# Rebalancing the opening phase across ScalarE, VectorE and GpSimd, and rotating the LoRA loop on VectorE

A Trainium2 kernel in raw Bass, reviewed for correctness before it was run.

## The reference

~~~python
import numpy as np
import jax
import jax.numpy as jnp
def _softmax(x, axis=-1):
    return jax.nn.softmax(x, axis=axis)
def _gelu(x):
    return jax.nn.gelu(x, approximate=True)
def _silu(x):
    return jax.nn.silu(x)
def _sigmoid(x):
    return jax.nn.sigmoid(x)
def _layernorm(x, axis=-1, eps=1e-05):
    m = jnp.mean(x, axis=axis, keepdims=True)
    v = jnp.var(x, axis=axis, keepdims=True)
    return (x - m) / jnp.sqrt(v + eps)
def _scatter_add(tgt, idx, src, axis=0):
    return tgt.at[idx].add(src)
def _segment_sum(src, seg, n):
    return jax.ops.segment_sum(src, seg, n)
kernel_name = 'mk_cond_resid_d2_seqx_r4_9cbcfe'
def setup_inputs(seed: int=0):
    np.random.seed(seed)
    _w = jnp.asarray
    def _rec_inputs():
        import jax
        import jax.numpy as jnp
        _rk = jax.random.key(seed)
        x = -0.0003929 + 0.9999 * jax.random.normal(jax.random.fold_in(_rk, 1), (32, 64, 1024), jnp.float32)
        _lenS = 64 - jax.random.randint(jax.random.fold_in(_rk, 7), (32,), 0, max(1, 64 // 4) + 1, jnp.int32)
        _lenS2 = 64 - jax.random.randint(jax.random.fold_in(_rk, 8), (32,), 0, max(1, 64 // 4) + 1, jnp.int32)
        itok_B_78_3631 = jax.random.randint(jax.random.fold_in(_rk, 11), (32,), 78, 908, jnp.int32)
        itok_B_0_23 = jax.random.randint(jax.random.fold_in(_rk, 12), (32,), 0, 24, jnp.int32)
        return (x, itok_B_78_3631, itok_B_0_23)
    x, itok_B_78_3631, itok_B_0_23 = _rec_inputs()
    def _L0_cond_setup():
        import math
        import jax, jax.numpy as jnp
        import numpy as np
        B, H, N, L = (16, 64, 64, 1024)
        DT_MIN, DT_MAX = (0.001, 0.1)
        def _get_kernel(log_dt, C, log_A_real, A_imag, length):
            dt = jnp.exp(log_dt)
            Cc = C[..., 0] + 1j * C[..., 1]
            A = -jnp.exp(log_A_real) + 1j * A_imag
            dtA = A * dt[:, None]
            Ct = Cc * (jnp.exp(dtA) - 1.0) / A
            P = dtA[:, :, None] * jnp.arange(length, dtype=jnp.float32)
            K = 2.0 * jnp.einsum('hn,hnl->hl', Ct, jnp.exp(P)).real
            return K
        key = jax.random.key(seed)
        ks = jax.random.split(key, 5)
        u = jax.random.normal(ks[0], (B, H, L), dtype=jnp.float32)
        log_dt = jax.random.uniform(ks[1], (H,), dtype=jnp.float32) * (math.log(DT_MAX) - math.log(DT_MIN)) + math.log(DT_MIN)
        C = jax.random.normal(ks[2], (H, N, 2), dtype=jnp.float32)
        log_A_real = jnp.log(0.5 * jnp.ones((H, N), dtype=jnp.float32))
        A_imag = math.pi * jnp.broadcast_to(jnp.arange(N, dtype=jnp.float32), (H, N))
        D = jax.random.normal(ks[3], (H,), dtype=jnp.float32)
        length = jax.random.randint(ks[4], (B,), 1, L + 1, dtype=jnp.int32)
        return {'u': u, 'log_dt': log_dt, 'C': C, 'log_A_real': log_A_real, 'A_imag': A_imag, 'D': D, 'length': length}
    _L0_cond_all = _L0_cond_setup()
    _L0_cond_in = {k: v for k, v in _L0_cond_all.items() if k in ('log_dt', 'C', 'log_A_real', 'A_imag', 'D')}
    del _L0_cond_all
    def _L1_cond_setup():
        import jax, jax.numpy as jnp
        import numpy as np
        R = 16
        ALPHA = 32
        SCALING = ALPHA / R
        SLOTS = 32
        IN_F = 1024
        OUT_F = 1024
        B, T = (8, 256)
        key = jax.random.key(seed)
        k1, k2, k3, k4, k5, k6 = jax.random.split(key, 6)
        x = jax.random.normal(k1, (B, T, IN_F), dtype=jnp.float32)
        adapter_mapping = jax.random.randint(k2, (B,), 0, SLOTS, dtype=jnp.int32)
        W = jax.random.normal(k3, (OUT_F, IN_F), dtype=jnp.float32) * 0.02
        b = jax.random.normal(k4, (OUT_F,), dtype=jnp.float32) * 0.02
        lora_As = jax.random.normal(k5, (SLOTS, IN_F, R), dtype=jnp.float32) * 0.02
        lora_Bs = jax.random.normal(k6, (SLOTS, R, OUT_F), dtype=jnp.float32) * 0.02
        return {'x': x, 'adapter_mapping': adapter_mapping, 'W': W, 'b': b, 'lora_As': lora_As, 'lora_Bs': lora_Bs}
    _L1_cond_all = _L1_cond_setup()
    _L1_cond_in = {k: v for k, v in _L1_cond_all.items() if k in ('W', 'b', 'lora_As', 'lora_Bs')}
    del _L1_cond_all
    return {'x': x, 'itok_B_78_3631': itok_B_78_3631, 'itok_B_0_23': itok_B_0_23, 'L0_cond_log_dt': _L0_cond_in['log_dt'], 'L0_cond_C': _L0_cond_in['C'], 'L0_cond_log_A_real': _L0_cond_in['log_A_real'], 'L0_cond_A_imag': _L0_cond_in['A_imag'], 'L0_cond_D': _L0_cond_in['D'], 'L1_cond_W': _L1_cond_in['W'], 'L1_cond_b': _L1_cond_in['b'], 'L1_cond_lora_As': _L1_cond_in['lora_As'], 'L1_cond_lora_Bs': _L1_cond_in['lora_Bs']}
def reference(x, itok_B_78_3631, itok_B_0_23, L0_cond_log_dt, L0_cond_C, L0_cond_log_A_real, L0_cond_A_imag, L0_cond_D, L1_cond_W, L1_cond_b, L1_cond_lora_As, L1_cond_lora_Bs):
    import jax
    import jax.numpy as jnp
    def _L0_cond_ref(u, log_dt, C, log_A_real, A_imag, D, length):
        import math
        import jax, jax.numpy as jnp
        import numpy as np
        B, H, N, L = (16, 64, 64, 1024)
        DT_MIN, DT_MAX = (0.001, 0.1)
        def _get_kernel(log_dt, C, log_A_real, A_imag, length):
            dt = jnp.exp(log_dt)
            Cc = C[..., 0] + 1j * C[..., 1]
            A = -jnp.exp(log_A_real) + 1j * A_imag
            dtA = A * dt[:, None]
            Ct = Cc * (jnp.exp(dtA) - 1.0) / A
            P = dtA[:, :, None] * jnp.arange(length, dtype=jnp.float32)
            K = 2.0 * jnp.einsum('hn,hnl->hl', Ct, jnp.exp(P)).real
            return K
        Bq, Hq, Lq = u.shape
        K = _get_kernel(log_dt, C, log_A_real, A_imag, Lq)
        n = 2 * Lq
        kf = jnp.fft.rfft(K, n=n)
        uf = jnp.fft.rfft(u, n=n)
        y = jnp.fft.irfft(uf * kf[None], n=n)[..., :Lq]
        y = y + u * D[:, None]
        mask = (jnp.arange(Lq)[None, :] < length[:, None]).astype(u.dtype)
        return y * mask[:, None, :]
    def _L1_cond_ref(x, adapter_mapping, W, b, lora_As, lora_Bs):
        import jax, jax.numpy as jnp
        import numpy as np
        R = 16
        ALPHA = 32
        SCALING = ALPHA / R
        SLOTS = 32
        IN_F = 1024
        OUT_F = 1024
        B, T = (8, 256)
        base_out = jnp.einsum('bti,oi->bto', x, W) + b
        A = lora_As[adapter_mapping]
        Bm = lora_Bs[adapter_mapping]
        lora_h = jnp.einsum('bti,bir->btr', x, A)
        lora_out = jnp.einsum('btr,bro->bto', lora_h, Bm)
        return base_out + lora_out * SCALING
    x = x + _L0_cond_ref(x, L0_cond_log_dt, L0_cond_C, L0_cond_log_A_real, L0_cond_A_imag, L0_cond_D, itok_B_78_3631)
    x = x + _L1_cond_ref(x, itok_B_0_23, L1_cond_W, L1_cond_b, L1_cond_lora_As, L1_cond_lora_Bs)
    return x
_drawn_inputs = setup_inputs
def setup_inputs(seed=0):
    import zlib
    import numpy as np
    out = dict(_drawn_inputs(seed))
    spreads = {'L0_cond_log_A_real': (-0.6931471824645996, 0.2)}
    factors = {'L1_cond_b': 5.485}
    for name, (base, spread) in spreads.items():
        noise = np.random.default_rng([zlib.crc32(name.encode()), seed]).standard_normal(out[name].shape)
        drawn = base * np.exp(spread * noise) if base else spread * noise
        out[name] = jnp.asarray(drawn.astype(out[name].dtype))
    for name, factor in factors.items():
        out[name] = (out[name] * factor).astype(out[name].dtype)
    return out
~~~

## The kernel before

This version passed the check below.

Parts that the change does not touch are left out, as marked.

~~~python
from contextlib import ExitStack
import concourse.bass as bass
from concourse import mybir
ALU = mybir.AluOpType
ACT = mybir.ActivationFunctionType
AX_X = mybir.AxisListType.X
F32 = mybir.dt.float32
F32R = mybir.dt.float32r
I32 = mybir.dt.int32
P = 128
B, H, L = 32, 64, 1024
N = 64
Q = 128
ND = L // Q
G = 8
NG = H // G
R = 16
SLOTS = 32
NT = B // 2
WARM = 16
PI = 3.141592653589793
TWO_PI = 6.2831850
ROUND = 12582912.0
# ... lines 24 to 26 left out
NJ = Q + 1
MA, MB = 8, 16
# ... lines 29 to 48 left out
def conv_then_lora(nc, xT, xB, par, dvec, lens, slots, wT, bias2, loraA, loraB, consts, out):
    kpad = nc.dram_tensor("kpad", [2, G, 2 * Q], F32, kind="Internal").ap()
    with ExitStack() as ctx:
        def sb(name, shape, dt=F32, stack=ctx):
            return stack.enter_context(nc.sbuf_tensor(name, shape, dt))
        def sem(name):
            return ctx.enter_context(nc.semaphore(name))
# ... lines 56 to 93 left out
        KB = 3 * 32 + 2
# ... lines 95 to 103 left out
        bias_t = sb("bias_t", [KB, L], stack=two)
        zt = sb("zt", [P, ND, 2, H], stack=two)
        xs_hi, xs_lo = [], []
        for u in range(2):
            xs_hi.append(sb(f"xs_hi{u}", [P, ND, P], F32R, stack=two))
            xs_lo.append(sb(f"xs_lo{u}", [P, ND, P], F32R, stack=two))
        res = [sb(f"res{u}", [P, L], stack=two) for u in range(2)]
        two.close()
        psU = ctx.enter_context(nc.psum_tensor("psU", [P, G, 256], F32))
        psY = ctx.enter_context(nc.psum_tensor("psY", [P, 2, 512], F32))
        psV = ctx.enter_context(nc.psum_tensor("psV", [P, 2, 512], F32))
        in_par = sem("in_par")
        in_small = sem("in_small")
        in_x = [sem(f"in_x{u}") for u in range(2)]
        in_w = sem("in_w")
        zeros_made = sem("zeros_made")
        zeros_stored = sem("zeros_stored")
        k_stored = sem("k_stored")
        hankel_in = sem("hankel_in")
        flipped = sem("flipped")
        toep_ready = sem("toep_ready")
        dve_step = sem("dve_step")
        rates_ready = sem("rates_ready")
        act_param = sem("act_param")
        freq_ready = sem("freq_ready")
        lam_args = sem("lam_args")
        lam_ready = sem("lam_ready")
        turn_ready = sem("turn_ready")
        whole_ready = sem("whole_ready")
        frac_ready = sem("frac_ready")
        sin_ready = sem("sin_ready")
        modes_ready = sem("modes_ready")
        mag_ready = sem("mag_ready")
        coef_ready = sem("coef_ready")
        rot_ready = sem("rot_ready")
        exps_ready = sem("exps_ready")
        fwd_ready = sem("fwd_ready")
        v_made = sem("v_made")
        v_ready = sem("v_ready")
        u_ready = sem("u_ready")
        kcol_ready = sem("kcol_ready")
        k_turned = sem("k_turned")
        krow_ready = sem("krow_ready")
        scan_step = sem("scan_step")
        crossed = sem("crossed")
        u_copied = sem("u_copied")
        pool_step = sem("pool_step")
        two_c = sem("two_c")
        y_ready = sem("y_ready")
        y_taken = sem("y_taken")
        mask_ready = sem("mask_ready")
        w_eye = sem("w_eye")
        w_hi_ready = sem("w_hi_ready")
        w_lo_ready = sem("w_lo_ready")
        in_a = [sem(f"in_a{u}") for u in range(2)]
        in_b = [sem(f"in_b{u}") for u in range(2)]
        in_bias = sem("in_bias")
# ... lines 161 to 176 left out
        STEPS = 5 * (ND - 2)
        HELPED = ND - 2
        CG = 4
        HS = CG + 4
        EARLY = H - G
        YQ = G // 2
        def scan_base(q):
            return 0 if isinstance(q, int) and q == 0 else q * STEPS - HELPED
        def scan_end(q):
            return scan_base(q) + STEPS - (HELPED if isinstance(q, int) and q in (0, NG - 1) else 0)
        def wait_layer1(eng):
            eng.wait_ge(y_taken, 2 + NG * YQ)
        def fraction(eng, q):
            eng.wait_ge(whole_ready, q + 1)
            eng.tensor_tensor(phase[:], turn[:], phase[:], ALU.subtract).then_inc(frac_ready, 1)
        def powers(eng, q, half):
            eng.wait_ge(sin_ready, q + 1)
            eng.wait_ge(mag_ready, q + 2)
            if not (isinstance(q, int) and q == 0):
                eng.wait_ge(v_made, q * 2 - 2 + half + 1)
                eng.wait_ge(fwd_ready, q * 2 - 2 + half + 1)
            rows = slice(4 * half, 4 * half + 4)
            eng.tensor_tensor(exps_rev[:, rows, :], phase[:, rows, :], mag[:, rows, :],
                              ALU.mult).then_inc(exps_ready, 1)
        def rotation(eng, q):
            if not (isinstance(q, int) and q == 0):
                eng.wait_ge(v_made, q * 2)
            else:
                eng.wait_ge(coef_ready, 4)
            eng.tensor_tensor(rot[:].rearrange("p c a n -> p (c a) n"),
                               cst[:, C_M2:C_M2 + N].unsqueeze(1).to_broadcast([P, 2 * G, N]),
                               coef[:, bass.ds(q * G, G), :].rearrange("p c a -> p (c a)").unsqueeze(2)
                               .to_broadcast([P, 2 * G, N]), ALU.mult).then_inc(rot_ready, 1)
        block = ctx.enter_context(nc.Block())
        @block.sync
        def _(sp):
# ... lines 213 to 224 left out
            sp.dma_start(prm, par).then_inc(in_par, 16)
            sp.dma_start(len_sb[:], lens).then_inc(in_small, 16)
            sp.dma_start(d_sb[:], dvec).then_inc(in_small, 16)
            sp.dma_start(slot_ids[:], slots).then_inc(in_small, 16)
            load_x(0, 0)
            sp.wait_ge(zeros_made, 1)
# ... lines 231 to 257 left out
            for u in range(2):
                load_xt(u, u)
                load_ab(u, u)
            sp.wait_ge(rot_ready, NG + 1)
            sp.wait_ge(u_ready, 2 * NG)
            sp.wait_ge(kcol_ready, NG)
            sp.dma_start(bias[3 * 32:KB, :], bias2).then_inc(in_bias, 16)
            def tile(t, u, last=False):
# ... lines 266 to 271 left out
                for half in range(2):
                    sp.wait_ge(out_taken, t * 2 + 4 + half + 1)
                    cols = slice(512 * half, 512 * half + 512)
                    sp.dma_start(out[bass.ds(t * P, P), cols], res[u][:, cols]).then_inc(out_stored[u], 16)
            with sp.Fori(0, NT // 2 - 1) as i:
                for u in range(2):
                    tile(i * 2 + u, u)
            for u in range(2):
                tile(NT - 2 + u, u, last=True)
            for u in range(2):
                sp.wait_ge(out_stored[u], 32 * (NT // 2 + 1))
        @block.tensor
        def _(pe):
            def make_v(q):
                pe.wait_ge(rot_ready, q + 1)
                for half in range(2):
                    pe.wait_ge(exps_ready, q * 2 + half + 1)
                    if not isinstance(q, int):
                        pe.wait_ge(toep_ready, q * 2 - 2 + half + 1)
                    elif q == 1:
# ... lines 292 to 299 left out
            def inject(q, u, i):
                pe.wait_ge(in_x[u], i * 16 + 16)
                for half in range(2):
                    pe.wait_ge(v_ready, q * 2 + half + 1)
                    if not (isinstance(q, int) and q == 0):
                        pe.wait_ge(u_copied, q * 2 - 2 + half + 1)
                    for k in range(4):
# ... lines 307 to 311 left out
            def turn_k(q):
                pe.wait_ge(kcol_ready, q + 1)
                if isinstance(q, int) and q == 1:
                    pe.wait_ge(toep_ready, 1)
                pe.matmul(psV[0:G, 0, 0:Q], kcol[:], cst[:, C_REV:C_REV + Q],
                          start=True, stop=True).then_inc(k_turned, 1)
            def flip(q):
                pe.wait_ge(hankel_in, q * 16 + 16)
                for half in range(2):
                    if isinstance(q, int) and q == 0:
                        pe.wait_ge(v_ready, 2 + half + 1)
                    pe.matmul(psV[:, half, :], cst[:, C_REV:C_REV + Q],
                              hank[:, 4 * half:4 * half + 4, :].rearrange("p c j -> p (c j)"),
                              start=True, stop=True).then_inc(flipped, 1)
            def outputs(g, u):
                for r in range(YQ):
# ... lines 328 to 341 left out
                    mm.then_inc(y_ready, 1)
            pe.wait_ge(in_small, 64)
            pe.wait_ge(lam_args, 1)
            for _ in range(WARM):
# ... lines 346 to 364 left out
            def tile(t, u):
                acc = psU[:, 4 * u:4 * u + 4, :].rearrange("p a f -> p (a f)")
                pe.wait_ge(xs_lo_ready, t + 1)
                pe.wait_ge(a_ready, t + 1)
                for c in range(ND):
                    k = c % CG
                    mm = pe.matmul(psY[32 * k:32 * k + 2 * R, u, 0:P], a_f[u][:, c, :],
                                   xt[u][:, c, :, :].rearrange("p b h -> p (b h)"),
                                   start=(c < CG), stop=(c >= ND - CG))
                mm.then_inc(h_ready, 1)
                pe.wait_ge(w_lo_ready, NG)
                pe.wait_ge(out_taken, t * 2 + 2)
                for half in range(2):
                    cols = slice(512 * half, 512 * half + 512)
                    for c in range(ND):
                        for v, w in ((xs_hi, w_hi), (xs_hi, w_lo), (xs_lo, w_hi)):
                            pe.matmul(acc[:, cols], v[u][:, c, :], w[:, c, cols],
                                      start=(c == 0 and w is w_hi and v is xs_hi), stop=False)
                    if half == 0:
                        pe.wait_ge(h_step, t * HS + HS)
                        pe.wait_ge(b_ready, t + 1)
                    pe.matmul(acc[:, cols], h_stk[u][:, :], b_stk[u][:, cols],
                              start=False, stop=True).then_inc(out_ready, 1)
            with pe.Fori(0, NT // 2) as i:
                for u in range(2):
                    tile(i * 2 + u, u)
        @block.scalar
        def _(act):
            def turns(q, part=range(G)):
                act.wait_ge(frac_ready, q)
                for c in part:
                    a = act.activation(turn[:, c, :], cst[:, C_J:C_J + NJ], ACT.Identity,
                                       bias=cst[:, C_OFF:C_OFF + 1], scale=freq[:, bass.ds(q * G + c, 1)])
                if c == G - 1:
                    a.then_inc(turn_ready, 1)
            def sines(q):
                act.wait_ge(frac_ready, q + 1)
                act.activation(phase[:], phase[:], ACT.Sin, scale=TWO_PI).then_inc(sin_ready, 1)
            def forward(q, u):
                for half in range(2):
                    act.wait_ge(exps_ready, q * 2 + half + 1)
                    if half == 0 and not isinstance(q, int):
                        act.wait_ge(y_ready, q * YQ - YQ)
                    rows = slice(4 * half, 4 * half + 4)
                    act.activation(exps[u][:, rows, :], exps_rev[:, rows, Q - 1::-1],
                                   ACT.Copy).then_inc(fwd_ready, 1)
            def copy_v(q):
                for half in range(2):
                    act.wait_ge(v_made, q * 2 + half + 1)
                    if not (isinstance(q, int) and q == 0):
                        act.wait_ge(u_ready, q * 2 - 2 + half + 1)
                        act.wait_ge(kcol_ready, q)
                    act.activation(vin[:, 4 * half:4 * half + 4, :].rearrange("p c s -> p (c s)"),
                                   psV[:, half, :], ACT.Copy).then_inc(v_ready, 1)
            def copy_u(q, u):
                for half in range(2):
                    act.wait_ge(u_ready, q * 2 + half + 1)
                    if half == 0 and not isinstance(q, int):
                        act.wait_ge(y_ready, q * YQ - YQ)
                    rows = slice(4 * half, 4 * half + 4)
                    act.activation(st[u][:, rows, :, :].rearrange("p c d b -> p c (d b)"),
                                   psU[:, rows, 0:(ND - 1) * B], ACT.Copy).then_inc(u_copied, 1)
            def k_rows(q):
                act.wait_ge(k_turned, q + 1)
                if not (isinstance(q, int) and q == 0):
                    act.wait_ge(k_stored, q * 16)
                act.activation(krow[:, 1:Q], psV[0:G, 0, 1:Q], ACT.Copy).then_inc(krow_ready, 1)
                act.activation(krow[:, 0:1], psV[0:G, 0, 0:1], ACT.Identity,
                               bias=d_sb[:, bass.ds(q, 1)]).then_inc(krow_ready, 1)
            def copy_toep(q, u, half):
                act.wait_ge(flipped, q * 2 + half + 1)
                if half == 0 and not (isinstance(q, int) and q < 2):
                    act.wait_ge(y_ready, q * YQ - YQ)
                act.activation(toep[u][:, 4 * half:4 * half + 4, :].rearrange("p c j -> p (c j)"),
                               psV[:, half, :], ACT.Copy).then_inc(toep_ready, 1)
            def split_w(g):
                act.wait_ge(w_eye, g + 1)
                act.activation(w_hi[:, bass.ds(g, 1), :], w_raw[:, bass.ds(g, 1), :],
                               ACT.Copy).then_inc(w_hi_ready, 1)
            def take_y(g, r):
                act.wait_ge(y_ready, g * YQ + r + 1)
                act.activation(x[:, bass.ds(g * G + 2 * r, 2), :],
                               psY[:, r % 2, :].rearrange("p (a f) -> p a f", a=2), ACT.Copy).then_inc(y_taken, 1)
            act.dma_start(cst[:], consts).then_inc(in_small, 16)
            tmp = st[1][:].rearrange("p g d b -> p (g d b)")
            act.wait_ge(rates_ready, 2)
            act.activation(tmp[:, 4 * H:5 * H], tmp[:, 2 * H:3 * H], ACT.Tanh, scale=0.5).then_inc(act_param, 1)
            act.activation(tmp[:, 5 * H:6 * H], tmp[:, 2 * H:3 * H], ACT.Exp, scale=float(Q)).then_inc(act_param, 1)
            act.wait_ge(lam_args, 1)
            act.activation(modes[:, 0:H, :], modes[:, 0:H, :], ACT.Exp).then_inc(modes_ready, 1)
            act.wait_ge(lam_args, 2)
            act.activation(tmp[:, 8 * H:12 * H], tmp[:, 8 * H:12 * H], ACT.Sin, scale=TWO_PI).then_inc(act_param, 1)
            sines(0)
            turns(1)
            forward(0, 0)
            copy_v(0)
            sines(1)
            copy_u(0, 0)
            k_rows(0)
            sines(2)
            forward(1, 1)
            copy_v(1)
            copy_u(1, 1)
            for half in range(2):
                copy_toep(0, 0, half)
            with act.Fori(0, 3) as i:
                for u in range(2):
                    g = i * 2 + u
                    k_rows(g + 1)
                    split_w(g)
                    turns(g + 3, range(0, 1))
                    take_y(g, 0)
                    turns(g + 3, range(1, 4))
                    take_y(g, 1)
                    turns(g + 3, range(4, 7))
                    take_y(g, 2)
                    turns(g + 3, range(7, 8))
                    take_y(g, 3)
                    for half in range(2):
# ... lines 484 to 522 left out
            split_first(slice(EARLY, H), 2)
            with act.Fori(0, NT // 2 - 1) as i:
                for u in range(2):
                    t = i * 2 + u
                    split_x(t + 1, 1 - u)
                    gather_a(t + 1, 1 - u, i + u)
                    take(t, u, i)
            split_x(NT - 1, 1)
            gather_a(NT - 1, 1, NT // 2 - 1)
            take(NT - 2, 0, NT // 2 - 1)
            take(NT - 1, 1, NT // 2 - 1)
        @block.vector
        def _(dve):
            count = [0]
            def step(ins):
                mark(ins)
                dve.wait_ge(dve_step, count[0])
            def mark(ins):
                count[0] += 1
                ins.then_inc(dve_step, 1)
            tmp = st[1][:].rearrange("p g d b -> p (g d b)")
            def col(k, n=1):
                return tmp[:, k * H:(k + n) * H]
            def whole(q):
                dve.wait_ge(turn_ready, q + 1)
                if not (isinstance(q, int) and q == 0):
                    dve.wait_ge(exps_ready, q * 2)
                dve.tensor_scalar(phase[:], turn[:], ROUND, -ROUND, ALU.add, ALU.add).then_inc(whole_ready, 1)
            def sum_k(q):
                dve.wait_ge(v_ready, q * 2 + 2)
                if not (isinstance(q, int) and q == 0):
                    dve.wait_ge(k_turned, q)
                dve.tensor_reduce(kcol[:], vin[:, :, 0:N], AX_X, ALU.add).then_inc(kcol_ready, 1)
            def scan(q, u, fillers, helped=False):
                base = scan_base(q)
                size = 4 if helped else 5
                fillers = list(fillers)
                def fill():
                    piece = fillers.pop(0) if fillers else None
                    if piece:
                        piece[0](*piece[1:])
# ... lines 564 to 566 left out
                dve.wait_ge(u_copied, q * 2 + 2)
                if not (isinstance(q, int) and q == 0):
                    dve.wait_ge(scan_step, base)
                for d in range(1, ND - 1):
                    done = base + size * (d - 1)
                    if d > 1:
                        fill()
                        dve.wait_ge(scan_step, done)
                    dve.tensor_tensor(sa[:], s[:, :, d - 1, :], own, ALU.mult).then_inc(scan_step, 1)
                    dve.tensor_tensor(sx[0:N], s[N:P, :, d - 1, :], cross[N:P], ALU.mult).then_inc(scan_step, 1)
                    if not helped:
                        dve.tensor_tensor(sx[N:P], s[0:N, :, d - 1, :], cross[0:N], ALU.mult).then_inc(scan_step, 1)
                    dve.wait_ge(scan_step, done + 1)
                    dve.tensor_tensor(s[:, :, d, :], s[:, :, d, :], sa[:], ALU.add).then_inc(scan_step, 1)
                    fill()
                    dve.wait_ge(scan_step, done + size - 1)
                    if helped:
                        dve.wait_ge(crossed, (HELPED if q else 0) + d)
                    dve.tensor_tensor(s[:, :, d, :], s[:, :, d, :], sx[:], ALU.add).then_inc(scan_step, 1)
                while fillers:
# ... lines 587 to 603 left out
            step(dve.tensor_scalar(q2_, r2, 1.0 / 5040, 1.0 / 720, ALU.mult, ALU.add))
            step(dve.tensor_tensor(q2_, q2_, r2, ALU.mult))
            for c in (1.0 / 120, 1.0 / 24, 1.0 / 6, 0.5, 1.0):
                step(dve.scalar_tensor_tensor(q2_, q2_, c, r2, ALU.add, ALU.mult))
            step(dve.scalar_tensor_tensor(col(0, 2), q2_, 1.0, p2, ALU.add, ALU.mult))
            dve.tensor_tensor(theta, aim, dt, ALU.mult).then_inc(rates_ready, 1)
            dve.scalar_tensor_tensor(decay, ea, -1.0, dt, ALU.mult, ALU.mult).then_inc(rates_ready, 1)
            dve.wait_ge(rates_ready, 2)
            dve.tensor_scalar(freq[:, 0:H], theta, 1.0 / (2 * PI), None, ALU.mult).then_inc(freq_ready, 1)
            dve.tensor_scalar(are, ea, -1.0, None, ALU.mult).then_inc(freq_ready, 1)
            dve.wait_ge(in_small, 64)
            jm = cst[:, C_EXP:C_EXP + MA + MB].unsqueeze(1).to_broadcast([P, H, MA + MB])
            dve.tensor_tensor(modes[:, 0:H, :], decay.unsqueeze(2).to_broadcast([P, H, MA + MB]), jm,
                              ALU.mult).then_inc(lam_args, 1)
            dve.wait_ge(freq_ready, 2)
            f = freq[:, 0:H]
            mark(dve.tensor_scalar(args[:, 0:H], f, float(Q), 0.25, ALU.mult, ALU.add))
            mark(dve.tensor_scalar(args[:, H:2 * H], f, float(Q), cst[:, C_OFFX:C_OFFX + 1], ALU.mult, ALU.add))
            step(dve.tensor_copy(args[:, 2 * H:3 * H], f))
            wh = col(12, 3)
            step(dve.tensor_scalar(wh, args[:, 0:3 * H], ROUND, -ROUND, ALU.add, ALU.add))
            step(dve.tensor_tensor(args[:, 0:3 * H], args[:, 0:3 * H], wh, ALU.subtract))
            dve.tensor_scalar(args[:, 3 * H:4 * H], args[:, 2 * H:3 * H], 0.5, None, ALU.mult).then_inc(lam_args, 1)
            om, em1 = col(15), col(16)
            dve.wait_ge(act_param, 1)
            step(dve.tensor_scalar(om, tanh, -1.0, 1.0, ALU.mult, ALU.add))
            step(dve.reciprocal(om, om))
            step(dve.scalar_tensor_tensor(em1, tanh, 2.0, om, ALU.mult, ALU.mult))
            whole(0)
            fraction(dve, 0)
            den, wr, wi = col(22), col(24), col(26)
            dve.wait_ge(two_c, 3)
            step(dve.reciprocal(den, den))
            mark(dve.scalar_tensor_tensor(wr, wr, 2.0, den, ALU.mult, ALU.mult))
            mark(dve.scalar_tensor_tensor(wi, wi, 2.0, den, ALU.mult, ALU.mult))
            s_own, s_cross, s_th, s_half = (args[:, k * H:(k + 1) * H] for k in range(4))
            sq, cosm, nr, ni, m1, m2, m3, m4 = (col(k) for k in (20, 21, 12, 13, 14, 15, 17, 18))
            dve.wait_ge(act_param, 3)
            mark(dve.tensor_tensor(sq, s_half, s_half, ALU.mult))
            step(dve.scalar_tensor_tensor(ni, em1, 1.0, s_th, ALU.add, ALU.mult))
            step(dve.tensor_scalar(cosm, sq, -2.0, 1.0, ALU.mult, ALU.add))
            step(dve.tensor_tensor(cosm, em1, cosm, ALU.mult))
            step(dve.scalar_tensor_tensor(nr, sq, -2.0, cosm, ALU.mult, ALU.add))
            mark(dve.tensor_tensor(m1, nr, wr, ALU.mult))
            mark(dve.tensor_tensor(m2, ni, wi, ALU.mult))
            mark(dve.tensor_tensor(m3, nr, wi, ALU.mult))
            step(dve.tensor_tensor(m4, ni, wr, ALU.mult))
            dve.tensor_tensor(coef[0:N, 0:H, 0], m1[0:N, :], m2[0:N, :], ALU.subtract).then_inc(coef_ready, 1)
            dve.tensor_tensor(coef[0:N, 0:H, 1], m3[0:N, :], m4[0:N, :], ALU.add).then_inc(coef_ready, 1)
            dve.tensor_tensor(coef[N:P, 0:H, 0], m3[N:P, :], m4[N:P, :], ALU.add).then_inc(coef_ready, 1)
            dve.tensor_tensor(coef[N:P, 0:H, 1], m2[N:P, :], m1[N:P, :], ALU.subtract).then_inc(coef_ready, 1)
            rotation(dve, 0)
            whole(1)
            fraction(dve, 1)
            dve.tensor_tensor(lam_own[:], s_own, eq, ALU.mult).then_inc(lam_ready, 1)
            dve.tensor_tensor(lam_cross[:], s_cross, eq, ALU.mult).then_inc(lam_ready, 1)
            dve.tensor_tensor(mask[:], cst[:, C_LPOS:C_LPOS + ND].unsqueeze(2).to_broadcast([P, ND, B]),
                              len_sb[:].unsqueeze(1).to_broadcast([P, ND, B]), ALU.is_lt).then_inc(mask_ready, 1)
            powers(dve, 1, 0)
            powers(dve, 1, 1)
            sum_k(0)
            whole(2)
            fraction(dve, 2)
            dve.wait_ge(lam_ready, 2)
            scan(0, 0, [None, None, None, None, None, (sum_k, 1)], helped=True)
            with dve.Fori(0, 3) as i:
                for u in range(2):
                    g = i * 2 + u
                    scan(g + 1, 1 - u, [None] * 5 + [(whole, g + 3)])
                    sum_k(g + 2)
            scan(7, 1, [], helped=True)
            def x1_early(rows, n, taken):
                dve.wait_ge(y_taken, taken)
                z = x[:].rearrange("p h (d b) -> p d b h", b=B)[:, :, 0:2, rows]
                m = mask[:, :, 0:2].unsqueeze(3).to_broadcast([P, ND, 2, rows.stop - rows.start])
                dve.tensor_tensor(zt[:, :, :, rows], z, m, ALU.mult).then_inc(first_masked, 1)
                dve.wait_ge(in_xt[0], 16)
                dve.wait_ge(first_masked, n)
                dve.tensor_tensor(xt[0][:, :, :, rows], xt[0][:, :, :, rows], zt[:, :, :, rows],
                                  ALU.add).then_inc(x1_first, 1)
            def low_early(rows, n, last=False):
                dve.wait_ge(first_hi, n)
                ins = dve.tensor_tensor(xs_lo[0][:].rearrange("p d (b h) -> p d b h", b=2)[:, :, :, rows],
                                        xt[0][:, :, :, rows],
                                        xs_hi[0][:].bitcast(F32).rearrange("p d (b h) -> p d b h", b=2)[:, :, :, rows],
                                        ALU.subtract)
                if last:
                    ins.then_inc(xs_lo_ready, 1)
            def make_x1(t, u, i):
                z = x[:].rearrange("p h (d b) -> p d b h", b=B)[:, :, bass.ds(t * 2, 2), :]
# ... lines 694 to 706 left out
            def stack_b(t, u, i):
# ... lines 708 to 712 left out
                dve.tensor_tensor(b_stk[u][64:96, :], b_raw[u][:], b_stk[u][0:32, :].bitcast(F32),
                                  ALU.subtract).then_inc(b_ready, 1)
            def stack_h(t, u):
                dve.wait_ge(h_ready, t + 1)
                own = cst[0:2 * R, C_BM:C_BM + P]
                h = h_sum[:]
                dve.tensor_copy(h, psY[0:32, u, 0:P]).then_inc(h_step, 1)
                for k in range(1, CG):
                    dve.wait_ge(h_step, t * HS + k)
                    dve.tensor_tensor(h, psY[32 * k:32 * k + 32, u, 0:P], h, ALU.add).then_inc(h_step, 1)
                dve.wait_ge(h_step, t * HS + CG)
                dve.tensor_tensor(h_f32[:], h, own, ALU.mult).then_inc(h_step, 1)
                dve.tensor_tensor(h_stk[u][0:32, :], h, own, ALU.mult).then_inc(h_step, 1)
                dve.tensor_tensor(h_stk[u][64:96, :], h, own, ALU.mult).then_inc(h_step, 1)
                dve.wait_ge(h_step, t * HS + CG + 3)
                dve.tensor_tensor(h_stk[u][32:64, :], h_f32[:], h_stk[u][0:32, :].bitcast(F32),
                                  ALU.subtract).then_inc(h_step, 1)
            x1_early(slice(0, EARLY), 1, 2 + (NG - 1) * YQ)
            for u in range(2):
                mark(dve.memset(h_stk[u][3 * 32:KB, :].bitcast(F32), 1.0))
            dve.wait_ge(in_bias, 16)
            rows = slice(3 * 32, KB)
            hi = b_stk[0][rows, :]
            dve.wait_ge(flipped, 2 * NG)
            step(dve.tensor_copy(hi, bias[rows, :]))
            step(dve.tensor_scalar(bias_t[rows, :], hi.bitcast(F32), cst[rows, C_SEL:C_SEL + 1], None, ALU.mult))
            step(dve.scalar_tensor_tensor(hi, bias[rows, :], cst[rows, C_SEL + 1:C_SEL + 2], bias_t[rows, :],
                                          ALU.mult, ALU.add))
            step(dve.tensor_copy(b_stk[1][rows, :], hi.bitcast(F32)))
            low_early(slice(0, EARLY), 1)
            x1_early(slice(EARLY, H), 2, 2 + NG * YQ)
            low_early(slice(EARLY, H), 2, last=True)
            stack_b(0, 0, 0)
            make_x1(1, 1, 0)
            with dve.Fori(0, NT // 2 - 1) as i:
                for u in range(2):
                    t = i * 2 + u
                    stack_h(t, u)
                    low_x(t + 1, 1 - u)
                    stack_b(t + 1, 1 - u, i + u)
                    make_x1(t + 2, u, i + 1)
            stack_h(NT - 2, 0)
            low_x(NT - 1, 1)
            stack_b(NT - 1, 1, NT // 2 - 1)
            stack_h(NT - 1, 1)
        @block.gpsimd
        def _(pool):
            def magnitude(q):
                if not (isinstance(q, int) and q == 0):
                    pool.wait_ge(exps_ready, q * 2)
                else:
                    pool.wait_ge(modes_ready, 1)
                t = modes[:, bass.ds(q * G, G), :]
                pool.tensor_tensor(mag[:, :, 0:Q].rearrange("p c (m n) -> p c m n", m=MA),
                                   t[:, :, MB:MB + MA].unsqueeze(3).to_broadcast([P, G, MA, MB]),
                                   t[:, :, 0:MB].unsqueeze(2).to_broadcast([P, G, MA, MB]),
                                   ALU.mult).then_inc(mag_ready, 1)
            def eye_w(g):
                pool.wait_ge(in_w, g * 16 + 16)
                d = w_raw[:, bass.ds(g, 1), bass.ds(g * Q, Q)]
                pool.tensor_tensor(d, d, cst[:, C_EYE:C_EYE + P].unsqueeze(1), ALU.add).then_inc(w_eye, 1)
            def low_w(g):
                pool.wait_ge(w_hi_ready, g + 1)
                pool.tensor_tensor(w_lo[:, bass.ds(g, 1), :], w_raw[:, bass.ds(g, 1), :], w_hi[:, bass.ds(g, 1), :].bitcast(F32),
                                   ALU.subtract).then_inc(w_lo_ready, 1)
            pool.memset(credit[0:1, 0:1], 0.0).then_inc(y_taken, 2)
            pool.memset(credit[0:1, 1:2], 0.0).then_inc(out_ready, 4)
            pool.memset(credit[0:1, 2:3], 0.0).then_inc(out_taken, 4)
            pool.memset(credit[0:1, 3:4], 0.0).then_inc(out_stored[0], 32)
            pool.memset(credit[0:1, 4:5], 0.0).then_inc(out_stored[1], 32)
            tmp = st[1][:].rearrange("p g d b -> p (g d b)")
            def first_turns(q):
                for c in range(G):
                    ins = pool.tensor_scalar(turn[:, c, :], cst[:, C_J:C_J + NJ], freq[:, q * G + c:q * G + c + 1],
                                             cst[:, C_OFF:C_OFF + 1], ALU.mult, ALU.add)
                ins.then_inc(turn_ready, 1)
            def help_scan(q, u):
                pool.wait_ge(lam_ready, 2)
                pool.wait_ge(u_copied, q * 2 + 2)
                cross = lam_cross[0:N, q * G:q * G + G].unsqueeze(2).to_broadcast([N, G, B])
                for d in range(1, ND - 1):
                    if scan_base(q) + 4 * (d - 1) > 0:
                        pool.wait_ge(scan_step, scan_base(q) + 4 * (d - 1))
                    pool.tensor_tensor(sx[N:P], st[u][0:N, :, d - 1, :], cross, ALU.mult).then_inc(crossed, 1)
            pool.wait_ge(in_small, 64)
            pool.wait_ge(freq_ready, 2)
            first_turns(0)
            def col(k):
                return tmp[:, k * H:(k + 1) * H]
            are, aim, cr, ci = col(6), prm[:, 2, :], prm[:, 3, :], prm[:, 4, :]
            for n, (o, a, b) in enumerate(((22, are, are), (23, aim, aim), (24, cr, are), (25, ci, aim),
                                           (26, ci, are), (27, cr, aim))):
                pool.tensor_tensor(col(o), a, b, ALU.mult).then_inc(pool_step, 1)
            pool.wait_ge(pool_step, 6)
            pool.tensor_tensor(col(22), col(22), col(23), ALU.add).then_inc(two_c, 1)
            pool.tensor_tensor(col(24), col(24), col(25), ALU.add).then_inc(two_c, 1)
            pool.tensor_tensor(col(26), col(26), col(27), ALU.subtract).then_inc(two_c, 1)
            magnitude(0)
            powers(pool, 0, 0)
            powers(pool, 0, 1)
            magnitude(1)
            pool.wait_ge(frac_ready, 2)
            first_turns(2)
            eye_w(0)
            rotation(pool, 1)
            pool.wait_ge(rot_ready, 2)
            help_scan(0, 0)
            pool.wait_ge(crossed, HELPED)
            magnitude(2)
            rotation(pool, 2)
            with pool.Fori(0, 3) as i:
                for u in range(2):
                    g = i * 2 + u
                    powers(pool, g + 2, 0)
                    powers(pool, g + 2, 1)
                    magnitude(g + 3)
                    low_w(g)
                    fraction(pool, g + 3)
                    eye_w(g + 1)
                    rotation(pool, g + 3)
            eye_w(7)
            pool.wait_ge(w_eye, NG)
            help_scan(7, 1)
            pool.wait_ge(crossed, 2 * HELPED)
            low_w(6)
            low_w(7)
def kernel(**inputs):
    import numpy as np
    import concourse.bacc as bacc
    from concourse.bass_utils import run_bass_kernel_spmd
    a = {k: np.asarray(v) for k, v in inputs.items()}
    both = lambda m: np.concatenate([m, m], axis=0)
    ld = np.broadcast_to(a["L0_cond_log_dt"][None, :], (P, H))
    c = a["L0_cond_C"]
    arrays = {
        "xT": np.ascontiguousarray(a["x"].reshape(B, H, ND, Q).transpose(3, 1, 2, 0).reshape(Q, H, ND * B)),
        "xB": np.ascontiguousarray(a["x"].reshape(NT, 2, H, ND, Q).transpose(0, 4, 3, 1, 2)
                                   .reshape(NT * Q, ND * 2 * H)),
        "par": np.ascontiguousarray(np.stack(
            [ld, both(a["L0_cond_log_A_real"].T), both(a["L0_cond_A_imag"].T),
# ... lines 853 to 864 left out
    args = [nc.dram_tensor(n, v.shape, mybir.dt.from_np(v.dtype), kind="ExternalInput").ap()
            for n, v in arrays.items()]
    out = nc.dram_tensor("out", (B * H, L), F32, kind="ExternalOutput").ap()
# ... lines 868 to 871 left out
~~~

## The change

The first block of phase turns is divided between GpSimd (channels 0–3) and ScalarE (channels 4–7) so that VectorE can begin rounding it sooner; a new semaphore `turn_half` reports the GpSimd half. The second rotation moves from GpSimd to VectorE, and `magnitude(2)` moves ahead of the helped scan, so that GpSimd does not hold up the second group. In the second layer the VectorE loop is rotated so that `stack_h(0, 0)` runs as soon as the first LoRA product exists, before `make_x1(1, 1, 0)`, and each trip ends with the next tile's `stack_h`.

~~~diff
--- before.py
+++ after.py
@@ -128,8 +128,9 @@
         freq_ready = sem("freq_ready")
         lam_args = sem("lam_args")
         lam_ready = sem("lam_ready")
         turn_ready = sem("turn_ready")
+        turn_half = sem("turn_half")
         whole_ready = sem("whole_ready")
         frac_ready = sem("frac_ready")
         sin_ready = sem("sin_ready")
         modes_ready = sem("modes_ready")
@@ -390,9 +391,13 @@
                     tile(i * 2 + u, u)
         @block.scalar
         def _(act):
             def turns(q, part=range(G)):
-                act.wait_ge(frac_ready, q)
+                if isinstance(q, int) and q == 0:
+                    act.wait_ge(in_small, 64)
+                    act.wait_ge(freq_ready, 2)
+                else:
+                    act.wait_ge(frac_ready, q)
                 for c in part:
                     a = act.activation(turn[:, c, :], cst[:, C_J:C_J + NJ], ACT.Identity,
                                        bias=cst[:, C_OFF:C_OFF + 1], scale=freq[:, bass.ds(q * G + c, 1)])
                 if c == G - 1:
@@ -449,8 +454,9 @@
             tmp = st[1][:].rearrange("p g d b -> p (g d b)")
             act.wait_ge(rates_ready, 2)
             act.activation(tmp[:, 4 * H:5 * H], tmp[:, 2 * H:3 * H], ACT.Tanh, scale=0.5).then_inc(act_param, 1)
             act.activation(tmp[:, 5 * H:6 * H], tmp[:, 2 * H:3 * H], ACT.Exp, scale=float(Q)).then_inc(act_param, 1)
+            turns(0, range(G // 2, G))
             act.wait_ge(lam_args, 1)
             act.activation(modes[:, 0:H, :], modes[:, 0:H, :], ACT.Exp).then_inc(modes_ready, 1)
             act.wait_ge(lam_args, 2)
             act.activation(tmp[:, 8 * H:12 * H], tmp[:, 8 * H:12 * H], ACT.Sin, scale=TWO_PI).then_inc(act_param, 1)
@@ -628,8 +634,9 @@
             dve.wait_ge(act_param, 1)
             step(dve.tensor_scalar(om, tanh, -1.0, 1.0, ALU.mult, ALU.add))
             step(dve.reciprocal(om, om))
             step(dve.scalar_tensor_tensor(em1, tanh, 2.0, om, ALU.mult, ALU.mult))
+            dve.wait_ge(turn_half, 1)
             whole(0)
             fraction(dve, 0)
             den, wr, wi = col(22), col(24), col(26)
             dve.wait_ge(two_c, 3)
@@ -658,8 +665,9 @@
             dve.tensor_tensor(lam_own[:], s_own, eq, ALU.mult).then_inc(lam_ready, 1)
             dve.tensor_tensor(lam_cross[:], s_cross, eq, ALU.mult).then_inc(lam_ready, 1)
             dve.tensor_tensor(mask[:], cst[:, C_LPOS:C_LPOS + ND].unsqueeze(2).to_broadcast([P, ND, B]),
                               len_sb[:].unsqueeze(1).to_broadcast([P, ND, B]), ALU.is_lt).then_inc(mask_ready, 1)
+            rotation(dve, 1)
             powers(dve, 1, 0)
             powers(dve, 1, 1)
             sum_k(0)
             whole(2)
@@ -742,17 +750,17 @@
             low_early(slice(0, EARLY), 1)
             x1_early(slice(EARLY, H), 2, 2 + NG * YQ)
             low_early(slice(EARLY, H), 2, last=True)
             stack_b(0, 0, 0)
+            stack_h(0, 0)
             make_x1(1, 1, 0)
             with dve.Fori(0, NT // 2 - 1) as i:
                 for u in range(2):
                     t = i * 2 + u
-                    stack_h(t, u)
                     low_x(t + 1, 1 - u)
                     stack_b(t + 1, 1 - u, i + u)
                     make_x1(t + 2, u, i + 1)
-            stack_h(NT - 2, 0)
+                    stack_h(t + 1, 1 - u)
             low_x(NT - 1, 1)
             stack_b(NT - 1, 1, NT // 2 - 1)
             stack_h(NT - 1, 1)
         @block.gpsimd
@@ -780,13 +788,13 @@
             pool.memset(credit[0:1, 2:3], 0.0).then_inc(out_taken, 4)
             pool.memset(credit[0:1, 3:4], 0.0).then_inc(out_stored[0], 32)
             pool.memset(credit[0:1, 4:5], 0.0).then_inc(out_stored[1], 32)
             tmp = st[1][:].rearrange("p g d b -> p (g d b)")
-            def first_turns(q):
-                for c in range(G):
+            def first_turns(q, part, done):
+                for c in part:
                     ins = pool.tensor_scalar(turn[:, c, :], cst[:, C_J:C_J + NJ], freq[:, q * G + c:q * G + c + 1],
                                              cst[:, C_OFF:C_OFF + 1], ALU.mult, ALU.add)
-                ins.then_inc(turn_ready, 1)
+                ins.then_inc(done, 1)
             def help_scan(q, u):
                 pool.wait_ge(lam_ready, 2)
                 pool.wait_ge(u_copied, q * 2 + 2)
                 cross = lam_cross[0:N, q * G:q * G + G].unsqueeze(2).to_broadcast([N, G, B])
@@ -795,9 +803,9 @@
                         pool.wait_ge(scan_step, scan_base(q) + 4 * (d - 1))
                     pool.tensor_tensor(sx[N:P], st[u][0:N, :, d - 1, :], cross, ALU.mult).then_inc(crossed, 1)
             pool.wait_ge(in_small, 64)
             pool.wait_ge(freq_ready, 2)
-            first_turns(0)
+            first_turns(0, range(G // 2), turn_half)
             def col(k):
                 return tmp[:, k * H:(k + 1) * H]
             are, aim, cr, ci = col(6), prm[:, 2, :], prm[:, 3, :], prm[:, 4, :]
             for n, (o, a, b) in enumerate(((22, are, are), (23, aim, aim), (24, cr, are), (25, ci, aim),
@@ -811,15 +819,14 @@
             powers(pool, 0, 0)
             powers(pool, 0, 1)
             magnitude(1)
             pool.wait_ge(frac_ready, 2)
-            first_turns(2)
+            first_turns(2, range(G), turn_ready)
+            magnitude(2)
             eye_w(0)
-            rotation(pool, 1)
-            pool.wait_ge(rot_ready, 2)
+            pool.wait_ge(w_eye, 1)
             help_scan(0, 0)
             pool.wait_ge(crossed, HELPED)
-            magnitude(2)
             rotation(pool, 2)
             with pool.Fori(0, 3) as i:
                 for u in range(2):
                     g = i * 2 + u
~~~

## The check

The check is the build for the chip, then a run in the instruction-level simulator with its race detector on. The run must end, and the outputs must be finite and agree with the reference within bounds. The ways it can end:

A. it passes
B. a data race: two accesses to the same memory (SBUF, PSUM or DRAM) that nothing orders, a PSUM bank conflict among them
C. a semaphore race: a wait that different increments can meet, or an increment or clear that is not ordered with a wait and can change what the wait sees
D. deadlock or hang: instructions wait on each other for ever, whether the build finds the cycle, the simulator stops, or the run times out
E. NaN or inf turns up in an output or on the way
F. wrong values: finite, but they differ from the reference by more than the check allows
G. a read of memory that was never written or still holds another tile's data, or an access out of bounds
H. the build refuses the kernel: no space, an operand or instruction that the hardware rules do not allow, or a check of the builder such as low-precision accumulation
I. the chip stops the program with an error

## The review, before the run

**Split of `turn` for q = 0.** GpSimd writes channels 0–3 and raises `turn_half`. ScalarE writes channels 4–7, and `if c == G - 1` holds at c = 7, so `turn_ready` reaches 1.
- VectorE runs `dve.wait_ge(turn_half, 1)`, then `whole(0)` waits `turn_ready` 1. Both halves are ordered before the read.
- The new ScalarE reads are covered by `act.wait_ge(in_small, 64)` (four DMAs of 16) and `act.wait_ge(freq_ready, 2)`. These are the waits GpSimd already used.
- Overwrites are safe. `turns(1)` waits `frac_ready` 1, which follows VectorE's reads of both halves. `first_turns(2, …)` waits `frac_ready` 2.
- `turn_ready` increments are ScalarE 1, ScalarE 2, GpSimd 3, then the ScalarE loop. Each after the first follows a `frac_ready` that itself needed the previous count, so no wait can be met by the wrong increment.

**A cycle through ScalarE?** `turns(0)` now precedes the modes `Exp`. Besides the `in_small` DMAs it needs only `freq_ready`, which VectorE produces from `rates_ready` without any ScalarE result. VectorE's later `act_param` 1 comes from the Tanh that precedes `turns(0)`. No cycle.

**`rotation(dve, 1)`.** It waits `v_made` 2, meaning PE has finished both halves of `make_v(0)` and no longer reads `rot`.
- `make_v(0)` needs `rot_ready` 1 (earlier on VectorE) and `exps_ready` 1 and 2. `whole(1)` on VectorE had already waited for `exps_ready` 2.
- The next VectorE calls, `powers(dve, 1, half)`, waited `v_made` 1 and 2 before the change as well, so no new cycle appears.
- `coef` was waited for on the same engine by `coef_ready` 4 in `rotation(dve, 0)`.
- `rotation(pool, 2)` waits `v_made` 4, which needs `make_v(1)` and so `rot_ready` 2. The writes of `rot` and the increments stay in order across engines.
- The total is 2 on VectorE + 1 + 6 on GpSimd = 9, matching `sp.wait_ge(rot_ready, NG + 1)`.

**`magnitude(2)` moved up.** It waits `exps_ready` 4, which is both `powers(dve, 1, …)`. That is the last read of the old `mag`. VectorE issues those before `scan(0, 0, …)`, and nothing there needs GpSimd's `help_scan` or `eye_w(0)`. `first_turns(2)` needs `fraction(dve, 1)`, also earlier. `powers(pool, 2, …)` still waits `mag_ready` 4.

**Replaced wait before `help_scan(0, 0)`.** `pool.wait_ge(w_eye, 1)` now waits for the last GpSimd instruction, as the pair `eye_w(7)` / `wait_ge(w_eye, NG)` does at the tail. `w_eye` is raised only by GpSimd. `split_w(0)` needs it only in the later ScalarE loop, so the delay of `eye_w(0)` cannot block anything.

**Rotated LoRA loop.** The old VectorE order was b0, x1(1), h0, low1, b1, x1(2), h1, and so on. The new order is b0, h0, x1(1), low1, b1, x1(2), h1, and so on. Only h0 moves.
- The loop runs t = 0..13, so `stack_h(t + 1, 1 - u)` covers 1..14; 0 stands before the loop and 15 after it. That makes 16 calls with correct parity (t = 13, u = 1 gives tile 14, buffer 0).
- `h_step` gains 8 per tile, equal to `HS`, so PE's `t * HS + HS` holds.
- `stack_h(t)` still precedes `low_x(t+1)`, `stack_b(t+1)` and `make_x1(t+2)`. Any protection those took from having seen `h_ready` t+1 remains.

**`stack_h(0, 0)` before `make_x1(1, 1, 0)`.** This is the place that deserves the least trust, because it can hang if PE's first LoRA product needs tile 1. `h_ready` 1 needs `xs_lo_ready` 1, from the preceding `low_early(..., last=True)`, and `a_ready` 1. The ScalarE loop gathers tiles 1..14 and its tail gathers 15. It is entered directly after `split_first(slice(EARLY, H), 2)`, so tile 0's gather must sit in the omitted lines before that, ahead of the first `split_x(1, …)`. Nothing waits on `make_x1(1)`. The `h_stk` memsets are complete because later `step` calls wait past their marks.

**PSUM, numerics, build.** Bank use is unchanged: `stack_h` reads `psY` bank u, and PE waits for `h_step` `t * HS + HS` before it writes bank 1−u for the next tile. The ScalarE form of the turns is the expression already used for q = 1. One more semaphore is within the 256 on the core, of which some are reserved. Loop wait expressions such as `(t + 1) * HS + k` have the same form as `scan_base(g + 1)`.

Chances: A 91, B 3, C 1, D 3, E 0.3, F 0.8, G 0.4, H 0.4, I 0.1.

Forecast: A.

## The result

The version passed the check.

## Which parts matter

Each of these was run through the same check:

- the change without its part at lines 394 to 453 (from `act.wait_ge(frac_ready, q)`) of the kernel before: deadlocked ("DeadlockException: Deadlock detected! / simulate(): machine quiescent with 29 timeline(s) still parked — deadlock: /   core 0 I-1150: parked on SemWait { wait: SyncWait { sync_type: semaphore, id: 120, ant_name: Some("frac_ready"), wait_mode: sem_ge_imm, wait_value: Some(1), wait_reg: None }, receive_overhead_ns: 8 }")

## Why

**The run with a part left out.** It drops the change at lines 394 to 453, which covers the edit inside `turns` and the new call `turns(0, range(G // 2, G))` ahead of `act.wait_ge(lam_args, 1)`. GpSimd still does only channels 0–3 and signals `turn_half`, so nothing raises `turn_ready` for the first group.
- VectorE, in code order: `dve.wait_ge(turn_half, 1)` passes, then `whole(0)` waits for `turn_ready` 1, and `fraction(dve, 0)` stands behind it.
- ScalarE, in code order: the modes `Exp`, the `Sin`, then `sines(0)`, which waits for `frac_ready` 1. `turns(1)`, its next source of `turn_ready`, stands behind that.
- GpSimd's other source, `first_turns(2, range(G), turn_ready)`, stands behind `pool.wait_ge(frac_ready, 2)`.

So every remaining `turn_ready` increment in the printed code needs a `frac_ready` that VectorE cannot give. The message, parked on `frac_ready` with value 1, fits `sines(0)`, though it names no engine. The ScalarE half is therefore load-bearing, both for its data and as the first `turn_ready` signal.

**Two producers of one tile.** `whole(0)` reads all of `turn`. Channels 4–7 are ordered by `turn_ready`, channels 0–3 by `turn_half`. Without the `turn_half` wait, VectorE could read channels 0–3 before GpSimd wrote them (not run). If GpSimd's half also raised `turn_ready`, the count would run one ahead and `whole(1)` could pass early (not run).

**No cycle through the early call.** `turns(0, …)` waits for `in_small` 64 and `freq_ready` 2. The printed `freq_ready` increments need only `rates_ready` 2, and ScalarE passed that wait already. The Tanh that VectorE needs through `act_param` 1 is issued before the call.

**`rotation(dve, 1)`.** Its wait is `v_made` 2, so the tensor engine has finished reading the old `rot`. It stands before `scan(0, 0, …)`, whose filler `(sum_k, 1)` waits for `v_ready` 4. That needs `make_v(1)`, hence `rot_ready` 2. Placed after that scan, the rotation would close a cycle on VectorE (not run). The next writer, `rotation(pool, 2)`, waits for `v_made` 4. The count ends at 2 + 1 + 6 = 9 = `NG + 1`.

**`magnitude(2)` before the helped scan.** It waits for `exps_ready` 4, which both `powers(dve, 1, …)` calls supply before VectorE enters the scan. GpSimd therefore still reaches `help_scan(0, 0)`.

**LoRA loop.** `stack_h` runs for tile 0 before the loop, tiles 1 to 14 in it, and tile 15 after it. That is sixteen calls, each adding 8 = `HS` to `h_step`. Keeping the old `stack_h(NT - 2, 0)` as well would have added a seventeenth set of 8 for sixteen tiles, and later `h_step` waits could pass early (not run). The only order that changes is `stack_h(0, 0)` against `make_x1(1, 1, 0)`.

**Not settled.** No run isolates the `rot`, `magnitude`, `w_eye` or `stack_h` changes; for them there is only the pass and the code. The place of tile 0's adapter gather and the additional `mag_ready` increment that `q + 2` implies are in lines left out. The pass shows only that they suffice.

## On a chip

No chip run is shown. Channels 4–7 of the first group now go through ScalarE's scale and bias, which the Trainium skill's page "ScalarE: Activation LUTs" gives as one fused multiply-add with a single rounding; whether the chip rounds these phases as the simulator does is left open, although `turns(1)` already used that form.

## The review in hindsight

The forecast was right. The deciding step was the `turn` split: the review counted that `c == G - 1` holds at c = 7, so the ScalarE half alone raises `turn_ready` to 1 and `turn_half` covers the rest. The run with that half left out deadlocked, as this reasoning implies; the one parked wait that is shown, `frac_ready` 1, fits it.

It also checked the cycle question at the same spot (`freq_ready` does not need a later ScalarE result) and counted the sixteen `stack_h` calls with their buffer parity.

One sentence is too broad: "Nothing waits on `make_x1(1)`". Tile 1 must depend on it later. What the argument needed is narrower: nothing on the path to `h_ready` 1 needs it. It put its least trust in the `stack_h(0, 0)` move, which no separate run tested.

## What to carry to other kernels

When one producer is split across two engines, check that the consumer waits for each half and that the old semaphore still gets exactly the increments per group that its waits count (here one, from a half that is really issued). Then place the new half in its engine's code order: it must stand before any wait on something the consumer makes after its own wait for that half (`turns(0, …)` itself rightly waits for VectorE's earlier `freq_ready`). The run with the ScalarE half left out deadlocked because every other printed increment of `turn_ready` stood behind the consumer's own `frac_ready`.
